# A change to a kernel

A Trainium2 kernel in raw Bass. Each change is traced through the code before it is run; then its result is given, and at the end why.

## The inputs

From the reference program:

~~~python
kernel_name = 'mk_gnn_preln_d4_gnn_r64_e9a030'
~~~

The reference program's inputs, by name, type and shape:

~~~text
x: float32 [100000, 128]
src: int32 [25000]
dst: int32 [25000]
edge_attr_128: float32 [25000, 128]
edge_attr_2: float32 [25000, 2]
L0_gnn_W_gea: float32 [128, 128]
L0_gnn_W_lin: float32 [128, 128]
L0_gnn_gamma: float32 [128]
L0_gnn_beta: float32 [128]
L1_gnn_W_lin: float32 [128, 128]
L1_gnn_att: float32 [4, 32]
L1_gnn_W_eb: float32 [4, 1]
L1_gnn_bias: float32 [128]
L1_gnn_W_res: float32 [128, 128]
L2_gnn_W: float32 [128, 384]
L3_gnn_W_l: float32 [128, 128]
L3_gnn_W_r: float32 [128, 128]
L3_gnn_b_l: float32 [128]
~~~

## The kernel

This version passes the check below. Parts that the changes do not touch are left out, as marked.

~~~python
import concourse.bass as bass
from concourse import mybir
from contextlib import ExitStack, contextmanager
f32 = mybir.dt.float32
bf16 = mybir.dt.bfloat16
i32 = mybir.dt.int32
ALU = mybir.AluOpType
ACT = mybir.ActivationFunctionType
AX = mybir.AxisListType
P = 125
J = 8
B = P * J
C = 128
# ... lines 14 to 22 left out
START = 64
FIRST = 16
# ... lines 25 to 41 left out
        self.by = {c: sum(p[3] == c for p in self.part) for c in "DA"}
        self.adders = sum(u.adds for u in units)
# ... lines 44 to 64 left out
def gnn_program(nc, x, src_pt, dst_pt, run_last, run_last_before, run_end_before, dst_next_pt, src_row, dst_row, dst_prev_row,
                edge_attr, edge_attr2_pt, w_gea, w_lin0, w_lin0_t, gamma, beta, w_lin1, att, w_eb, bias1, w_res1,
                w_self2, w_fwd2, w_bwd2, w_l3, w_r3, b_l3, out):
    N, E = x.shape[0], edge_attr.shape[0]
    NB, EIT, T = N // B, E // B, E // P
    assert NB * B == N and EIT * B == E and NB == 4 * EIT
    CW = C + 1
    PE_, DV, AC, GP, SP_ = nc.tensor, nc.vector, nc.scalar, nc.gpsimd, nc.sync
    def dram(name, shape, dt=f32):
        return nc.dram_tensor(name, shape, dt, kind="Internal").ap()
    slot_of = dram("slot_of", [N, 1], i32)
# ... lines 76 to 80 left out
    proj1 = dram("proj1", [2 * E, C])
# ... lines 82 to 84 left out
    fwd2 = dram("fwd2", [2 * E, C])
# ... lines 86 to 89 left out
    proj3 = dram("proj3", [2 * E, C])
# ... lines 91 to 101 left out
        sem = nc.alloc_semaphore(name)
# ... lines 103 to 105 left out
    used, fresh, primed = [], [], []
    def sem_of(ctx, name):
        return ctx.enter_context(cleared_semaphore(name))
    def dma_sem(ctx, name):
        sem = sem_of(ctx, name)
        fresh.remove(sem)
        primed.append(sem)
        return sem
    def prime(pool):
        for sem in primed:
# ... lines 116 to 120 left out
        for n, sem in enumerate(fresh):
# ... lines 122 to 124 left out
    def clear_semaphores():
        nc.clear_and_free_semaphores(used)
# ... lines 127 to 141 left out
    src_i = keep("src_i", [P, T], i32)
    dst_i = keep("dst_i", [P, T], i32)
# ... lines 144 to 148 left out
    lead_i = keep("lead_i", [P, T], i32)
    again = keep("again", [P, T])
    once_i = keep("once_i", [P, T], i32)
    slot_e = keep("slot_e", [P, T], i32)
    slot_v = keep("slot_v", [P, T], i32)
    reduced = keep("reduced", [P, T])
    slot_s = keep("slot_s", [P, T], i32)
    slot_d = keep("slot_d", [P, T], i32)
# ... lines 157 to 160 left out
    with ExitStack() as ctx:
        def tile(name, shape, dt=f32):
            return ctx.enter_context(nc.sbuf_tensor(name, shape, dt))
        nxt = tile("nxt", [P, T], i32)
        firsts, last = tile("firsts", [P, T], i32), tile("last", [P, EIT], i32)
# ... lines 166 to 177 left out
        after, after_col = tile("after", [1, EIT + 1]), tile("after_col", [EIT, 1])
        g_bank, a_bank, d_bank = (ctx.enter_context(nc.psum_tensor("c_" + n, [128, 512], f32)) for n in ("g", "a", "d"))
        loaded = sem_of(ctx, "c_loaded")
        dve = sem_of(ctx, "c_dve_step")
        idn = sem_of(ctx, "c_ident")
        moved = sem_of(ctx, "c_bias_moved")
        zset = sem_of(ctx, "c_zero_set")
        parted, kept = sem_of(ctx, "c_boundaries_found"), sem_of(ctx, "c_boundaries_stored")
        cleared, scanned, turned = sem_of(ctx, "c_next_cleared"), sem_of(ctx, "c_scanned"), sem_of(ctx, "c_turned")
# ... lines 187 to 213 left out
        def _(pool):
            GP.memset(ident[:, :], 0.0).then_inc(idn, 1)
# ... lines 216 to 218 left out
            GP.memset(later_tile[:, :], 1.0).then_inc(idn, 1)
# ... lines 220 to 222 left out
            GP.iota(slot_v[:, :], [[P, T]], base=E, channel_multiplier=1).then_inc(idn, 1)
            GP.iota(slot_e[:, :], [[P, T]], base=0, channel_multiplier=1).then_inc(idn, 1)
# ... lines 225 to 240 left out
        def _(v):
# ... lines 242 to 294 left out
            step(DV.tensor_copy(slot_d.rearrange("p (i j) -> p j i", j=J),
# ... lines 296 to 304 left out
        def _(a):
            a.wait_ge(zset, START + 1)
            for name in ("l1", "l3"):
# ... lines 308 to 314 stand in the diff
            for back, _, _, what in steps:
                if 0 <= n - back < count:
                    what(eng, n - back)
# ... lines 318 to 323 stand in the diff
                    what(eng, i - back if back else i)
        for n in range(end, count + last):
            peeled(n)
    class Stage:
        def __init__(self, ctx, tag, units, when=None, period=None, gram_bank=None, banks=4):
# ... lines 329 to 332 left out
            self.period = period or len(units)
# ... lines 334 to 336 left out
            s = lambda n: sem_of(ctx, f"{tag}_{n}")
# ... lines 338 to 357 left out
        def stats(self, v, i, k):
# ... lines 359 to 362 left out
            v.wait_ge(self.s_norm, i * (2 * n) + (2 * b + 2 - back * 2 * n + START))
            if self.u[k].ready:
                self.u[k].ready(v, i)
            for j in range(J):
                last = DV.bn_stats(st[:, j, :], x[:, j, :])
            last.then_inc(self.s_step, 1)
# ... lines 369 to 382 left out
        def coef(self, v, i, k):
            sm, n, u = self.sm[k % NST], self.plan.n, self.u[k]
            if u.known:
                b, back = self.plan.user(k, NST)
                v.wait_ge(self.s_norm, i * (2 * n) + (2 * b + 2 - back * 2 * n + START))
# ... lines 388 to 401 left out
        def norm(self, a, i, k):
# ... lines 403 to 406 left out
            if self.u[b].adds:
                a.wait_ge(self.s_xh, i * pl.adders + (pl.added(b) - back * pl.adders + START))
            scale, shift = self.factors(k)
            for j in range(J):
                ins = AC.activation(h[:, j, 0:C], self.u[k].x[:, j, :], ACT.Relu, scale=scale[:, j:j + 1],
                                    bias=shift[:, j:j + 1])
                if j % HALF == HALF - 1:
                    ins.then_inc(self.s_norm, 1)
        def turn(self, pe, i, k):
            pl, u, h = self.plan, self.u[k], self.h[k % NH]
            for half in range(2):
                pe.wait_ge(self.s_norm, START + i * (2 * pl.n) + 2 * k + half + 1)
# ... lines 419 to 456 left out
        def part(self, eng, i, k, half, q):
            n = self.plan.index(k, half, q)
            eng.wait_ge(self.s_mm, START + i * self.plan.parts + n + 1)
            return self.mm[n % self.banks][0:P, :].rearrange("p (j c) -> p j c", c=C)
        def vector(self, ends={}, at={}):
            steps = []
# ... lines 463 to 469 left out
        def scalar(self, ends={}, at={}):
            steps = []
# ... lines 472 to 479 left out
        def tensor(self, at={}):
            steps = []
# ... lines 482 to 491 left out
    class Tick:
# ... lines 493 to 511 left out
        def place(self, stage, at, before=None, back=1):
# ... lines 513 to 516 left out
        def end(self, v, i, layer):
# ... lines 518 to 524 left out
            if layer == 0:
                v.wait_ge(s.s_norm, START + i * (2 * s.plan.n) + 2 * k + 2)
                DV.tensor_tensor(xl[1][:, :, :], self.x0[:, :, :], s.h[k % NH][:, :, 0:C], ALU.add).then_inc(s.s_xh, 1)
                v.wait_ge(s.s_xh, START + i * s.plan.adders + s.plan.added(k))
# ... lines 529 to 540 left out
        def load(self, sp, i):
            s = self.stage
            wait_sp(sp, s.s_xh, i * s.plan.adders + (s.plan.added(self.k[0]) - s.plan.adders + START))
# ... lines 544 to 550 left out
        def moves(self, at={}):
            s = self.stage
            steps = [(s.when[self.k[0]] + 3 - s.period, 0, self.load)]
            last = at.get("store", (s.when[self.k[3]] + 3, 0))
            return steps + ([(*last, self.store)] if self.s_stored is not None else [])
    def wait_sw(pool, sem, value):
        pool.wait_ge(sem, value)
        pool.sem_inc(pool_passed, 1)
# ... lines 559 to 561 left out
    def gather(to, table, index):
        return GP.indirect_dma_start(out=to, out_offset=None, in_=table,
                                     in_offset=bass.IndirectOffsetOnAxis(ap=index, axis=0))
    def scatter(table, index, of, limit):
        return GP.indirect_dma_start(out=table, out_offset=bass.IndirectOffsetOnAxis(ap=index, axis=0), in_=of,
                                     in_offset=None, bounds_check=limit, oob_is_err=False)
# ... lines 568 to 573 left out
    class Chain:
        def __init__(self, sem, steps):
            self.sem, self.steps, self.n, self.i, self.eng = sem, steps, 0, None, None
        def start(self, eng, i):
            assert self.n in (0, self.steps), self.n
            self.eng, self.i, self.n = eng, i, 0
            return self.step
        def step(self, ins):
            self.n += 1
            assert self.n <= self.steps
            ins.then_inc(self.sem, 1)
# ... lines 585 to 591 stand in the diff
            self.V, self.width, self.drow, self.s_row = V, width, drow, s_row
            self.carry_bank, self.banks = carry_bank, banks
            per = 512 // width
# ... lines 595 to 597 left out
            s = lambda n: sem_of(ctx, f"{tag}_run_{n}")
            self.S, self.ends = t("S", [rows, J, P]), t("ends", [P, J * R])
            self.on, self.kept, self.total = t("on", [R, R]), t("kept", [R, width]), t("total", [P, J, width])
            if drow is not None:
                self.d8 = t("d8", [P + 1, J], i32)
            self.s_eq, self.s_step = s("equalities_ready"), s("step")
            self.s_carry, self.s_kept, self.s_sum, self.s_total = s("carry_in_psum"), s("carry_kept"), s("sum_in_psum"), s("sum_kept")
# ... lines 605 to 608 left out
        def load(self, sp, i):
            wait_sp(sp, self.s_sum, START + i * self.n)
# ... lines 611 to 618 left out
        def equalities(self, v, i):
            step = self.ch.start(v, i)
            v.wait_ge(self.s_sum, START + i * self.n)
# ... lines 622 to 627 left out
        def carry(self, pe, i):
            pe.wait_ge(self.s_eq, START + i + 1)
            pe.wait_ge(self.s_kept, START + i)
# ... lines 631 to 634 left out
        def keep_carry(self, a, i):
            a.wait_ge(self.s_carry, START + i + 1)
            self.moved(a, i)
            AC.activation(self.kept[:, :], self.carry_bank[0:R, :], ACT.Copy).then_inc(self.s_kept, 1)
        def move_carry(self, sp, i):
            wait_sp(sp, self.s_sum, START + i * self.n)
            wait_sp(sp, self.s_kept, START + i + 1)
            sp.dma_start(self.V[P:P + 1, :, :], self.kept[0:J, :]).then_inc(self.s_tail, 16)
        def moved(self, eng, i):
            eng.wait_ge(self.s_tail, START + i * 16)
# ... lines 645 to 647 left out
        def sums(self, *gs):
            def do(pe, i):
# ... lines 650 to 653 left out
                for g in gs:
# ... lines 655 to 659 left out
                    ins.then_inc(self.s_sum, 1)
            return do
        def keep_sums(self, *gs):
            def do(a, i):
                for g in gs:
                    a.wait_ge(self.s_sum, i * self.n + (g + 1 + START))
# ... lines 666 to 668 left out
        def used(self, eng, i):
            eng.wait_ge(self.s_sum, START + i * self.n)
        def ready(self, eng, i, g=None):
            g = self.n - 1 if g is None else g
            eng.wait_ge(self.s_total, i * self.n + (g + 1 + START))
    with ExitStack() as ctx:
        tile = lambda n, s, d=f32: ctx.enter_context(nc.sbuf_tensor("A_" + n, s, d))
        xu, xv = tile("xu", [P, J, C]), tile("xv", [P, J, C])
# ... lines 677 to 679 left out
        s_u, s_v = dma_sem(ctx, "A_src_rows"), dma_sem(ctx, "A_dst_rows")
        s_xg = [sem_of(ctx, f"A_x_block{n}") for n in range(4)]
        uU = Unit("U", xu, [("lin0", None, "A"), ("gea", None, "D")], adds=True,
                  ready=lambda v, i: v.wait_ge(s_u, FIRST + i * (16 * J) + 16 * J))
        uV = Unit("V", xv, [("lin0", None, "A")], adds=True,
                  ready=lambda v, i: v.wait_ge(s_v, FIRST + i * (16 * J) + 16 * J))
# ... lines 686 to 689 left out
        kU, kV, kG = 0, 2, (1, 3, 4, 5)
        st = Stage(ctx, "A", [uU, grams[0], uV, *grams[1:]], gram_bank=gram_bank, banks=3)
        pl = st.plan
# ... lines 693 to 697 left out
        drow, srow = tile("drow", [P + 1, B], i32), tile("srow", [P, B], i32)
# ... lines 699 to 703 left out
        hh = tile("hh", [P, J, C])
        none = tile("none", [P, 2 * CW])
# ... lines 706 to 713 stand in the diff
        counting = Chain(sem_of(ctx, "A_counting_step"), 2)
        s_once, s_cnt = sem_of(ctx, "A_once_ready"), sem_of(ctx, "A_later_counted")
        s_eqst = sem_of(ctx, "A_equalities_stored")
        s_last = sem_of(ctx, "A_last_slots_moved")
        runs = Runs(ctx, "A", V_all, 2 * C, s_dr, c_bank[:, 0:2 * C], [t_bank], drow=drow, stored=s_eqst)
        s_ag, s_both, s_crd = sem_of(ctx, "A_conv_ready"), sem_of(ctx, "A_conv_plus_y_ready"), sem_of(ctx, "A_corrections_read")
# ... lines 720 to 727 stand in the diff
        block = ctx.enter_context(nc.Block())
        @block.gpsimd
        def _(pool):
            GP.memset(upper[:, :], 1.0).then_inc(s_upper, 1)
            pool.wait_ge(s_upper, START + 1)
# ... lines 733 to 767 stand in the diff
            sp.dma_start(last_slot_row[:, :], slot_d[P - 1:P, :]).then_inc(s_last, 16)
            share = back.rearrange("(p r) c -> p (r c)", p=P)
# ... lines 770 to 781 left out
            def load_targets(sp, i):
                wait_sp(sp, runs.s_eq, START + i)
                sp.dma_start(drow[:, :], bcast_row(dst_row, i, P + 1)).then_inc(s_dr, 16)
# ... lines 785 to 787 left out
            def load_block(n):
                def do(sp, i):
                    wait_sp(sp, st.s_norm, i * (2 * pl.n) + (2 * kG[n] + 2 - 2 * pl.n + START))
# ... lines 791 to 793 left out
            def store_sum(k, n):
                def do(sp, i):
                    wait_sp(sp, st.s_xh, START + i * 2 + n)
                    split_load(sp, own(a0[k], i), a0b[k], s_sta[k])
                return do
            def store_y(sp, i):
                wait_sp(sp, st.s_done["A"], i * pl.by["A"] + pl.taken("A", kU))
# ... lines 801 to 819 left out
        def _(v):
# ... lines 821 to 825 left out
            for n in range(NH):
                last = DV.memset(st.h[n][:, :, C:CW], 1.0)
            last.then_inc(s_set, 1)
            v.wait_ge(s_upper, START + 2)
            def repeats(v, i):
# ... lines 831 to 841 left out
                DV.scalar_tensor_tensor(out=once_i[:, bass.ds(i * J, J)], in0=again[:, bass.ds(i * J, J)],
                                        scalar=float(N), in1=s8[:, :], op0=ALU.mult, op1=ALU.add).then_inc(s_once, 1)
            def add_h(v, i, k, to, x_, s_stored):
                v.wait_ge(s_stored, START + i * 32)
                v.wait_ge(st.s_norm, START + i * (2 * pl.n) + 2 * k + 2)
                DV.tensor_tensor(to[:, :, :], x_[:, :, :], st.h[k % NH][:, :, 0:C], ALU.add).then_inc(st.s_xh, 1)
# ... lines 848 to 871 left out
            def finish(v, i):
# ... lines 873 to 876 left out
                v.wait_ge(st.s_done["A"], i * pl.by["A"] + pl.taken("A", kV))
# ... lines 878 to 889 left out
        def _(a):
            a.wait_ge(s_set, START + 1)
# ... lines 892 to 895 left out
            def take_u(a, i):
                a.wait_ge(s_sty["S"], START + i * 32)
# ... lines 898 to 902 left out
            def keep_sums(g):
                def do(a, i):
                    if g == 0:
                        a.wait_ge(s_ag, START + i)
                    a.wait_ge(runs.s_sum, i * runs.n + (g + 1 + START))
# ... lines 908 to 916 left out
        def _(pe):
            pe.wait_ge(s_set, START + 1)
            PE_.matmul(gram_bank[:, 0:2 * CW], none[:, 0:C], none[:, :], start=True, stop=False)
            def carry(pe, i):
                pe.wait_ge(st.s_done["D"], i * pl.by["D"] + pl.taken("D", kU, 1, 1))
# ... lines 922 to 932 left out
    with ExitStack() as ctx:
# ... lines 934 to 941 left out
        step_ = sem_of(ctx, "N_dve_step")
        s_mm, s_std, s_moved = sem_of(ctx, "N_matmul"), sem_of(ctx, "N_std"), sem_of(ctx, "N_bias_moved")
        s_full = sem_of(ctx, "N_scaled")
        s_piece = sem_of(ctx, "N_pieces")
# ... lines 946 to 1004 left out
    with ExitStack() as ctx:
        tile = lambda n, s, d=f32: ctx.enter_context(nc.sbuf_tensor("W_" + n, s, d))
        x0, final = tile("x0", [P, J, C]), tile("final", [P, J, C])
        s_x0 = sem_of(ctx, "W_x_block")
        tick = Tick(x0, final, s_x0, None, 0)
        st = Stage(ctx, "W", tick.units, period=5)
# ... lines 1011 to 1017 left out
        def _(v):
            pipeline(v, st.period, st.vector(tick.ends()), 3)
        @block.scalar
        def _(a):
            pipeline(a, st.period, st.scalar(), 3)
        @block.tensor
        def _(pe):
            pipeline(pe, st.period, st.tensor(), 3)
    with ExitStack() as ctx:
        tile = lambda n, s, d=f32: ctx.enter_context(nc.sbuf_tensor("B_" + n, s, d))
        sem = lambda n: sem_of(ctx, "B_" + n)
        x0, final = tile("x0", [P, J, C]), tile("final", [P, J, C])
        s_x0, s_fin = sem("x_block"), sem("out_stored")
        a0b = {k: tile("a0" + k, [P, J, C]) for k in "DS"}
        yb = {k: tile("y0" + k, [P, J, C]) for k in "DS"}
        pj = {k: tile("proj" + k, [P, J, C]) for k in "DS"}
# ... lines 1034 to 1048 stand in the diff
        uS = Unit("S1", a0b["S"], [("lin1", None, "A"), ("sum1", bias3["l1"], "D")],
                  ready=lambda v, i: v.wait_ge(s_x1["S"], START + i + 1))
        uT = Unit("S2", x2s, [("self2", None, "A"), ("fwd2", None, "A"), ("bwd2", None, "A")],
                  ready=lambda v, i: v.wait_ge(st.s_done["D"], i * pl.by["D"] + pl.taken("D", kS, 1, 1)))
        t3, t2, t1, t0 = tick.units
        st = Stage(ctx, "B", [uS, t3, t2, t1, uT, t0, uD])
        kS, kT, kD = 0, 4, 6
        tick.place(st, (1, 2, 3, 5))
        pl = st.plan
        start_semaphores()
        block = ctx.enter_context(nc.Block())
        @block.gpsimd
        def _(pool):
# ... lines 1062 to 1084 stand in the diff
            def load(k, unit):
                def do(sp, i):
                    wait_sp(sp, st.s_done["D"], i * pl.by["D"] + pl.taken("D", unit, 1, 1, back=1))
# ... lines 1088 to 1090 left out
            def store(k, unit):
                def do(sp, i):
                    wait_sp(sp, st.s_done["A"], i * pl.by["A"] + pl.taken("A", unit))
                    split_load(sp, rows(proj1, i, E if k == "S" else 0), pj[k], s_pst[k])
                    wait_sp(sp, st.s_done["D"], i * pl.by["D"] + pl.taken("D", unit, 1, 1))
                    if k == "S":
                        split_load(sp, own(x2t["S"], i), x2s, s_xst)
# ... lines 1098 to 1111 left out
        def _(v):
# ... lines 1113 to 1123 left out
            def end(k, unit, to, s_stored):
# ... lines 1125 to 1154 left out
    with ExitStack() as ctx:
        tile = lambda n, s, d=f32: ctx.enter_context(nc.sbuf_tensor("C_" + n, s, d))
        sem = lambda n: sem_of(ctx, "C_" + n)
# ... lines 1158 to 1160 left out
        pu, pv = tile("pu", [P, J, C]), tile("pv", [P, J, C])
# ... lines 1162 to 1174 left out
        JH = J * H
        arg, ex = tile("arg", [P, 3 * JH + H]), tile("ex", [P, 3 * JH + H])
# ... lines 1177 to 1189 stand in the diff
        s_arg, s_ex, s_V = sem("exponents_ready"), sem("exp_ready"), sem("values_ready")
        s_x2 = sem("x2_ready")
        runs = Runs(ctx, "C", V_all, CH, s_dr, r_bank[:, 64:64 + CH], [t_bank])
        s_xst, s_2st = sem("stored_x2"), [sem(f"stored_part2{n}") for n in range(3)]
        tick = Tick(x0, final, s_x0, s_fin, 3 + EIT)
        uD = Unit("D2", x2b, [("self2", None, "A"), ("fwd2", None, "A"), ("bwd2", None, "A")],
                  ready=lambda v, i: v.wait_ge(s_x2, START + i + 1))
        st = Stage(ctx, "C", tick.units + [uD], period=6, when=[0, 1, 2, 3, 5], banks=3)
        kD = 4
        tick.place(st, range(4))
        pl = st.plan
# ... lines 1201 to 1205 left out
            return pv_kept[:, bass.ds((i % 2) * J, J), :]
        @block.gpsimd
# ... lines 1208 to 1238 stand in the diff
            sp.dma_start(eb_b[:, :], w_eb.to_broadcast([P, H])).then_inc(s_con2, 16)
            def load_boundaries(sp, i):
                wait_sp(sp, s_G, START + i)
# ... lines 1242 to 1248 left out
            def store_parts(sp, i):
                for q, to in enumerate((own(self2["D"], i), rows(fwd2, i), rows(bwd2, i))):
                    wait_sp(sp, st.s_done["A"], i * pl.by["A"] + pl.taken("A", kD, 1, q))
                    split_load(sp, to, part2[q], s_2st[q])
            pipeline(sp, st.period, tick.moves() + [(3 - 6, 2.5, runs.load), (-7, 1, load_boundaries), (-1, 1.5, load_res), (4, 4.5, store_x2),
# ... lines 1254 to 1257 left out
        def _(v):
# ... lines 1259 to 1261 left out
            DV.memset(f_last[:, :], -FAR).then_inc(s_set, 1)
            v.wait_ge(s_set, START + 1)
# ... lines 1264 to 1270 left out
            def logits(v, i):
                step = ch["logits"].start(v, i)
                v.wait_ge(s_ls, START + i + 1)
                v.wait_ge(s_pu, FIRST + i * (16 * J) + 16 * J)
# ... lines 1275 to 1282 left out
            def self_logits(v, i):
                step = ch["self"].start(v, i)
                v.wait_ge(s_kept, START + i + 1)
# ... lines 1286 to 1312 left out
            def values(v, i):
# ... lines 1314 to 1320 left out
                DV.tensor_tensor(before, before, f.unsqueeze(2).to_broadcast([R, H, HC]), ALU.mult).then_inc(s_V, 1)
            def finish(v, i):
# ... lines 1323 to 1336 left out
                v.wait_ge(st.s_norm, i * (2 * pl.n) + (2 * kD + 2 - 2 * pl.n + START))
# ... lines 1338 to 1342 left out
        def _(a):
            def keep_pv(a, i):
                a.wait_ge(s_pv, FIRST + i * (16 * J) + 16 * J)
                a.wait_ge(s_x2, i + (START - 1))
                AC.activation(kept_rows(i), pv[:, :, :], ACT.Copy).then_inc(s_kept, 1)
# ... lines 1348 to 1371 left out
        def _(pe):
            pe.wait_ge(s_set, START + 1)
# ... lines 1374 to 1387 left out
            def carry(pe, i):
                pe.wait_ge(s_V, START + i + 1)
# ... lines 1390 to 1394 left out
    with ExitStack() as ctx:
        tile = lambda n, s, d=f32: ctx.enter_context(nc.sbuf_tensor("D_" + n, s, d))
        sem = lambda n: sem_of(ctx, "D_" + n)
# ... lines 1398 to 1400 left out
        fu_all, bv = tile("fu", [P + 1, J, CW]), tile("bv", [P, J, CW])
        fu = fu_all[0:P]
# ... lines 1403 to 1405 left out
        Dt, r_all = tile("Dt", [P + 2, J, CW]), tile("r_all", [T // 2, 2, CW])
        not_last, l8 = tile("not_last", [P, 1]), tile("l8", [P, J])
# ... lines 1408 to 1420 stand in the diff
        s_freed = sem("adds_passed")
        s_fu, s_rg, s_add = (dma_sem(ctx, "D_" + n) for n in ("src_rows", "last_rows", "back_added"))
        s_dr, s_sr, s_sl, s_eq = sem("dst_row"), sem("src_row"), sem("self_loaded"), sem("equalities_ready")
        s_B, s_Bs = sem("back_in_psum"), sem("back_kept")
        runs = Runs(ctx, "D", fu_all, CW, s_dr, b_bank[0][:, 2 * CW:3 * CW], [t_bank], rows=P + 2)
        s_idx, s_sum, s_sst = sem("back_index_step"), sem("self_plus_mean"), sem("stored_self")
        ticks = [Tick(x0[k], final[k], s_x0[k], s_fin[k], 3 + 2 * EIT + k, 2, f"_{k}") for k in range(2)]
        st = Stage(ctx, "D", ticks[0].units + ticks[1].units, when=[0, 1, 2, 3, 5, 6, 7, 8], period=10, banks=2)
        ticks[0].place(st, range(4), ticks[1], 1)
        ticks[1].place(st, range(4, 8), ticks[0], 0)
        pl = st.plan
# ... lines 1432 to 1435 left out
        def _(pool):
            prime(pool)
# ... lines 1438 to 1469 stand in the diff
            def load_indices(sp, i):
                wait_sp(sp, s_eq, START + i)
                sp.dma_start(srow[:, :], bcast_row(src_row, i, P)).then_inc(s_sr, 16)
            def load_rows(sp, i):
                wait_sp(sp, s_bvm, START + i * len(GROUPS))
                runs.load(sp, i)
                sp.dma_start(runs.S[P + 1:P + 2].rearrange("p j q -> p (j q)"),
# ... lines 1477 to 1481 left out
            def load_self(sp, i):
                wait_sp(sp, s_sum, START + i)
                split_load(sp, selfb, own(self2["D"], i), s_sl)
            def store_sum(sp, i):
                wait_sp(sp, s_sum, START + i + 1)
# ... lines 1487 to 1493 left out
        def _(v):
# ... lines 1495 to 1498 left out
            DV.memset(r_all[:, :, :], 1.0).then_inc(s_set, 1)
            v.wait_ge(s_set, START + 1)
# ... lines 1501 to 1503 left out
            DV.tensor_tensor(by_pair(apart), pads[:, :].unsqueeze(1).to_broadcast([P, T // 2, 2]), by_pair(slot_s),
                             ALU.subtract).then_inc(s_idx, 1)
            v.wait_ge(s_idx, START + 1)
            DV.tensor_tensor(moved_on[:, :], apart[:, :], again[:, :], ALU.mult).then_inc(s_idx, 1)
            v.wait_ge(s_idx, START + 2)
            DV.tensor_tensor(idx[:, :], moved_on[:, :], slot_s[:, :], ALU.add).then_inc(s_set, 1)
            def same_source(v, i):
# ... lines 1511 to 1523 left out
                DV.tensor_tensor(firsts(idx), hit[:, :], firsts(slot_s), ALU.add).then_inc(s_ixr, 1)
# ... lines 1525 to 1531 left out
            def finish(v, i):
# ... lines 1533 to 1540 left out
                DV.tensor_tensor(sumb[:, :, :], meanb[:, :, :], selfb[:, :, :], ALU.add).then_inc(s_sum, 1)
# ... lines 1542 to 1544 left out
        def _(a):
            def keep_first(a, i):
                a.wait_ge(s_sum, START + i)
# ... lines 1548 to 1564 left out
            a.wait_ge(s_rg, FIRST + 32)
# ... lines 1566 to 1570 left out
        def _(pe):
            pe.wait_ge(s_set, START + 1)
            def carry(pe, i):
                pe.wait_ge(s_fu, FIRST + i * (16 * J) + 16 * J)
                pe.wait_ge(s_Bs, i * len(GROUPS) + (1 - len(GROUPS) + START))
                runs.carry(pe, i)
            def targets(pe, i):
                pe.wait_ge(s_masked, START + i + 1)
                pe.wait_ge(s_dr, START + i * 32 + 32)
# ... lines 1580 to 1598 left out
            pipeline(pe, st.period, st.tensor() + [(2, -1, carry), (2, 2, runs.sums(0)), (4, -1, runs.sums(1)),
                                                   (4, 0.5, runs.sums(2)), (3, -0.5, targets), (6, -0.5, backs)])
    with ExitStack() as ctx:
        tile = lambda n, s, d=f32: ctx.enter_context(nc.sbuf_tensor("E_" + n, s, d))
        sem = lambda n: sem_of(ctx, "E_" + n)
# ... lines 1604 to 1607 left out
        x4b = {k: tile("x4" + k, [P, J, C]) for k in "DS"}
        pj = {k: tile("proj" + k, [P, J, C]) for k in "DS"}
        rc8 = {k: tile("rc8" + k, [P, J]) for k in "DS"}
        s_in = {k: sem("loaded_" + k) for k in "DS"}
        s_x3 = {k: sem("x3_ready_" + k) for k in "DS"}
# ... lines 1613 to 1620 stand in the diff
        kk = {"D": 0, "S": 1}
        pl = st.plan
        ch = {k: Chain(sem("dve_step_" + k), 4) for k in "DS"}
        start_semaphores()
        block = ctx.enter_context(nc.Block())
        @block.gpsimd
        def _(pool):
# ... lines 1628 to 1640 stand in the diff
            def load(k, base):
                def do(sp, i):
                    wait_sp(sp, s_x3[k], START + i)
# ... lines 1644 to 1647 left out
            def store(k, base):
                def do(sp, i):
                    wait_sp(sp, st.s_done["A"], i * pl.by["A"] + pl.taken("A", kk[k]))
                    split_load(sp, rows(proj3, i, base), pj[k], s_pst[k])
                    wait_sp(sp, st.s_done["D"], i * pl.by["D"] + pl.taken("D", kk[k], 1, 1))
                    if k == "D":
                        split_load(sp, own(x4[k], i), x4b[k], s_xst)
# ... lines 1655 to 1660 left out
        def _(v):
            def start(k):
                def do(v, i):
# ... lines 1664 to 1671 left out
                    v.wait_ge(st.s_norm, i * (2 * pl.n) + (2 * n + 2 - 2 * pl.n + START))
# ... lines 1673 to 1676 left out
            def end(k):
                def do(v, i):
# ... lines 1679 to 1681 left out
                    else:
                        v.wait_ge(s_out, FIRST + i * (16 * J))
# ... lines 1684 to 1688 left out
            DV.tensor_tensor(far[:, :], slot_s[:, :], slot_v[:, :], ALU.not_equal).then_inc(s_idx, 1)
            v.wait_ge(s_idx, START + 1)
            DV.scalar_tensor_tensor(out=outs[:, :], in0=far[:, :], scalar=float(N), in1=src_i[:, :],
                                    op0=ALU.mult, op1=ALU.add).then_inc(s_idx, 1)
            pipeline(v, st.period, st.vector({0: end("D"), 1: end("S")}) + [(-1, 3, start("D")), (1, 3, start("S"))])
        @block.scalar
        def _(a):
# ... lines 1696 to 1700 left out
            pipeline(a, st.period, st.scalar({0: proj("D"), 1: proj("S")}))
        @block.tensor
        def _(pe):
            pipeline(pe, st.period, st.tensor())
    with ExitStack() as ctx:
        tile = lambda n, s, d=f32: ctx.enter_context(nc.sbuf_tensor("F_" + n, s, d))
        sem = lambda n: sem_of(ctx, "F_" + n)
# ... lines 1708 to 1720 stand in the diff
        start_semaphores()
        block = ctx.enter_context(nc.Block())
        @block.gpsimd
        def _(pool):
# ... lines 1725 to 1744 stand in the diff
            def load_x4(sp, i):
                wait_sp(sp, s_res, START + i)
                split_load(sp, x4d, own(x4["D"], i), s_ld)
            pipeline(sp, 1, [(-1, 1, runs.load), (0, 0, load_x4), (0, 0.5, runs.move_carry)])
        @block.vector
        def _(v):
            runs.clear()
            DV.memset(pu[:, :, C:CW], 1.0).then_inc(s_set, 1)
            v.wait_ge(s_set, START + 1)
            def finish(v, i):
# ... lines 1755 to 1760 left out
                v.wait_ge(s_ld, START + i * 32 + 32)
                v.wait_ge(s_out, FIRST + i * (16 * J))
                DV.tensor_tensor(outb[:, :, :], meanb[:, :, :], x4d[:, :, :], ALU.add).then_inc(s_res, 1)
# ... lines 1764 to 1772 left out
        def _(pe):
            pe.wait_ge(s_set, START + 1)
            def add_up(pe, i):
                pe.wait_ge(s_pu, FIRST + i * (16 * J) + 16 * J)
# ... lines 1777 to 1801 left out
    before = np.concatenate([none, ends[:-1, J - 1]])[None, :]
# ... lines 1803 to 1821 left out
~~~

## The check

Each version is built for the chip and then run in the instruction-level simulator with its race detector on. The run must end, and the outputs must be finite and agree with the reference within bounds. A version can fail by a data race, a semaphore race, a deadlock, NaN or inf, wrong values, a read of memory that it has not written, or a refusal by the build. The simulator fills memory that was never written with NaN and refuses most reads of bytes that still belong to an earlier tile. The race detector takes semaphore waits and drains, with what follows from them, as order. Queue order serves between TensorE's matmuls and transposes, except in the row-tile case below; on another engine it does not order a compute instruction's write after an earlier compute instruction's read, whatever the distance. It also counts as data races, when nothing orders them, two engines on one PSUM bank and 32-partition quadrant, reads included; two matmuls from different row tiles of one tiling mode into one bank and quadrant; and two Pool instructions in which different Q7 cores both read or both write the same 16 partitions, the cores being counted from each operand's start partition. A wait on an engine's compute instruction covers its earlier compute instructions. Most reads of SBUF or PSUM bytes last written under another tensor's name are refused, padding included.

## Change 1, to the kernel above

~~~diff
--- before.py
+++ after.py
@@ -308,7 +308,7 @@
                 for q in range(3):
                     a.dma_start(bias3[name][q:q + 1, :], piece[name][:, q, :]).then_inc(moved, 16)
             a.wait_ge(moved, START + 16 * 6)
-    def pipeline(eng, period, steps, count=EIT, tail=0):
+    def pipeline(eng, period, steps, count=EIT, tail=0, unroll=False):
         steps = sorted(((s // period, s % period, r, what) for s, r, what in steps), key=lambda t: t[1:3])
         first, last = min(t[0] for t in steps), max(t[0] for t in steps)
         def peeled(n):
@@ -318,6 +318,8 @@
         for n in range(first, last):
             peeled(n)
         end = max(last, count + first - tail)
+        if unroll:
+            end = last
         if end > last:
             with eng.Fori(last, end) as i:
                 for back, _, _, what in steps:
@@ -585,7 +587,10 @@
             self.eng.wait_ge(self.sem, self.i * self.steps + (self.n + START))
         def passed(self, eng, i):
             eng.wait_ge(self.sem, i * self.steps + (self.steps + START))
-    NAMED = 6
+    NAMED = 4
+    NAME_AFTER = (3, 7)
+    def column(t, i, j):
+        return t[:, i * J + j:i * J + j + 1]
     class Runs:
         def __init__(self, ctx, tag, V, width, s_row, carry_bank, banks, drow=None, stored=None, rows=P + 1):
             self.stored = stored
@@ -706,8 +711,6 @@
         zero = tile("zero", [P, J * CW])
         s8, l8 = tile("s8", [P, J], i32), tile("l8", [P, J])
         later = tile("later", [P, J])
-        src8, dst8 = tile("src8", [P, J], i32), tile("dst8", [P, J], i32)
-        once8, slot8 = tile("once8", [P, NAMED], i32), tile("slot8", [P, NAMED], i32)
         s_upper, s_set = sem_of(ctx, "A_upper_set"), sem_of(ctx, "A_constants_set")
         s_gl, s_dr, s_sr = sem_of(ctx, "A_gate_loaded"), sem_of(ctx, "A_dst_row"), sem_of(ctx, "A_src_row")
         s_gate = sem_of(ctx, "A_gate_ready")
@@ -720,8 +723,7 @@
         division = [Chain(sem_of(ctx, f"A_division_step{n}"), 2) for n in range(2)]
         s_sta = {k: sem_of(ctx, "A_stored_x_plus_h_" + k) for k in "DS"}
         s_sty = {k: sem_of(ctx, "A_stored_y_" + k) for k in "DS"}
-        s_cols2 = sem_of(ctx, "A_target_columns")
-        s_cols, s_map = sem_of(ctx, "A_source_columns"), dma_sem(ctx, "A_slot_named")
+        s_map = dma_sem(ctx, "A_slot_named")
         s_gram = sem_of(ctx, "A_gram_done")
         s_zset, s_zero = sem_of(ctx, "A_zeros_set"), sem_of(ctx, "A_back_cleared")
         start_semaphores()
@@ -733,35 +735,27 @@
             GP.affine_select(out=upper[:, :], in_=upper[:, :], compare_op=ALU.is_gt, fill=0.0, base=0,
                              pattern=[[1, P]], channel_multiplier=-1).then_inc(s_upper, 1)
             prime(pool)
-            NAME_AFTER = (2, 5, 7)
             def name_slot(pool, i, n):
                 wait_sw(pool, s_map, FIRST + i * (16 * NAMED) + 16 * n)
-                scatter(slot_of[:, :], once8[:, n:n + 1], slot8[:, n:n + 1], N - 1).then_inc(s_map, 16)
+                scatter(slot_of[:, :], column(once_i, i, n), column(slot_v, i, n), N - 1).then_inc(s_map, 16)
             def fetch_sources(pool, i):
-                pool.wait_ge(s_u, FIRST + i * (16 * J))
-                GP.tensor_copy(src8[:, :], src_i[:, bass.ds(i * J, J)]).then_inc(s_cols, 1)
                 pool.wait_ge(s_once, START + i + 1)
-                pool.wait_ge(s_map, FIRST + i * (16 * NAMED))
-                GP.tensor_copy(once8[:, :], once_i[:, bass.ds(i * J, NAMED)]).then_inc(s_cols, 1)
-                GP.tensor_copy(slot8[:, :], slot_v[:, bass.ds(i * J, NAMED)]).then_inc(s_cols, 1)
-                wait_sw(pool, s_cols, START + i * 3 + 3)
-                wait_sw(pool, st.s_norm, i * (2 * pl.n) + (2 * kU + 2 - 2 * pl.n + START))
-                wait_sw(pool, st.s_xh, i * pl.adders + (START - 1))
+                if i > 0:
+                    pool.wait_ge(st.s_norm, i * (2 * pl.n) + (2 * kU + 2 - 2 * pl.n + START))
+                    pool.wait_ge(st.s_xh, i * pl.adders + (START - 1))
                 for j in range(J):
-                    gather(xu[:, j, :], x[:, :], src8[:, j:j + 1]).then_inc(s_u, 16)
+                    gather(xu[:, j, :], x[:, :], column(src_i, i, j)).then_inc(s_u, 16)
                     if j in NAME_AFTER:
                         name_slot(pool, i, NAME_AFTER.index(j))
             def fetch_targets(pool, i):
-                pool.wait_ge(s_v, FIRST + i * (16 * J))
-                GP.tensor_copy(dst8[:, :], dst_i[:, bass.ds(i * J, J)]).then_inc(s_cols2, 1)
-                wait_sw(pool, s_cols2, START + i + 1)
-                wait_sw(pool, st.s_norm, i * (2 * pl.n) + (2 * kV + 2 - 2 * pl.n + START))
-                wait_sw(pool, st.s_xh, START + i * pl.adders)
+                if i > 0:
+                    pool.wait_ge(st.s_norm, i * (2 * pl.n) + (2 * kV + 2 - 2 * pl.n + START))
+                    wait_sw(pool, st.s_xh, START + i * pl.adders)
                 for j in range(J):
-                    gather(xv[:, j, :], x[:, :], dst8[:, j:j + 1]).then_inc(s_v, 16)
+                    gather(xv[:, j, :], x[:, :], column(dst_i, i, j)).then_inc(s_v, 16)
                     if j in NAME_AFTER:
                         name_slot(pool, i, NAMED // 2 + NAME_AFTER.index(j))
-            pipeline(pool, 1, [(0, 0, fetch_sources), (0, 1, fetch_targets)])
+            pipeline(pool, 1, [(0, 0, fetch_sources), (0, 1, fetch_targets)], unroll=True)
             pool.wait_ge(s_map, FIRST + 16 * NAMED * EIT)
         @block.sync
         def _(sp):
@@ -1034,15 +1028,13 @@
         res = tile("res", [P, J, C])
         x2s = tile("x2s", [P, J, C])
         part2 = [tile(f"part2{n}", [P, J, C]) for n in range(3)]
-        lead8, slot8 = tile("lead8", [P, J], i32), tile("slot8", [P, J], i32)
         s_in = {k: sem("loaded_" + k) for k in "DS"}
         s_x1 = {k: sem("x1_ready_" + k) for k in "DS"}
         bn_step = {k: Chain(sem("bn_step_" + k), 2) for k in "DS"}
         s_pst = {k: sem("stored_proj_" + k) for k in "DS"}
         s_rst, s_xst = sem("stored_res"), sem("stored_x2")
         s_2st = [sem(f"stored_part2{n}") for n in range(3)]
-        s_cols, s_map = sem("source_columns"), dma_sem(ctx, "B_source_named")
-        s_lcols, s_lmap = sem("lead_columns"), dma_sem(ctx, "B_lead_named")
+        s_map, s_lmap = dma_sem(ctx, "B_source_named"), dma_sem(ctx, "B_lead_named")
         tick = Tick(x0, final, s_x0, s_fin, 3)
         uD = Unit("D1", a0b["D"], [("lin1", None, "A"), ("res1", bias3["l1"], "D")],
                   ready=lambda v, i: v.wait_ge(s_x1["D"], START + i + 1))
@@ -1062,23 +1054,15 @@
             prime(pool)
             LATE = J - NAMED
             def name_sources(pool, i):
-                pool.wait_ge(s_map, FIRST + i * (16 * LATE))
-                GP.tensor_copy(lead8[:, 0:LATE], once_i[:, bass.ds(i * J + NAMED, LATE)]).then_inc(s_cols, 1)
-                GP.tensor_copy(slot8[:, 0:LATE], slot_v[:, bass.ds(i * J + NAMED, LATE)]).then_inc(s_cols, 1)
-                wait_sw(pool, s_cols, START + i * 2 + 2)
                 for n in range(LATE):
                     wait_sw(pool, s_map, FIRST + i * (16 * LATE) + 16 * n)
-                    scatter(slot_of[:, :], lead8[:, n:n + 1], slot8[:, n:n + 1], N - 1).then_inc(s_map, 16)
-            pipeline(pool, 1, [(0, 0, name_sources)])
+                    scatter(slot_of[:, :], column(once_i, i, NAMED + n), column(slot_v, i, NAMED + n), N - 1).then_inc(s_map, 16)
+            pipeline(pool, 1, [(0, 0, name_sources)], unroll=True)
             pool.wait_ge(s_map, FIRST + 16 * LATE * EIT)
             def name_leads(pool, i):
-                pool.wait_ge(s_lmap, FIRST + i * (16 * J))
-                GP.tensor_copy(lead8[:, :], lead_i[:, bass.ds(i * J, J)]).then_inc(s_lcols, 1)
-                GP.tensor_copy(slot8[:, :], slot_e[:, bass.ds(i * J, J)]).then_inc(s_lcols, 1)
-                wait_sw(pool, s_lcols, START + i * 2 + 2)
                 for j in range(J):
-                    scatter(slot_of[:, :], lead8[:, j:j + 1], slot8[:, j:j + 1], N - 1).then_inc(s_lmap, 16)
-            pipeline(pool, 1, [(0, 0, name_leads)])
+                    scatter(slot_of[:, :], column(lead_i, i, j), column(slot_e, i, j), N - 1).then_inc(s_lmap, 16)
+            pipeline(pool, 1, [(0, 0, name_leads)], unroll=True)
             pool.wait_ge(s_lmap, FIRST + 16 * T)
         @block.sync
         def _(sp):
@@ -1177,13 +1161,10 @@
         den, gd, ed = (tile(n, [P, J, H]) for n in ("den", "gd", "ed"))
         resb, x2b = tile("resb", [P, J, C]), tile("x2b", [P, J, C])
         part2 = [tile(f"part2{n}", [P, J, C]) for n in range(3)]
-        src8, pu8 = tile("src8", [P, J], i32), tile("pu8", [P, J], i32)
-        ss8, sd8 = tile("ss8", [P, J], i32), tile("sd8", [P, J], i32)
         t_bank, r_bank = psum("T"), psum("R")
         l_bank = psum("L")
         s_con, s_con2, s_set = sem("att_loaded"), sem("eb_loaded"), sem("constants_set")
         s_pu, s_pv, s_slots = (dma_sem(ctx, "C_" + n) for n in ("src_rows", "dst_rows", "slots_fetched"))
-        s_cols, s_src, s_tgt = sem("slots_copied"), sem("sources_copied"), sem("targets_copied")
         s_dr, s_rl = sem("equalities_loaded"), sem("res_loaded")
         s_lg, s_ls, s_kept = sem("logits_ready"), sem("self_logits_ready"), sem("pv_kept")
         s_lT, s_lgT, s_G, s_R = sem("logits_turned"), sem("logits_row_ready"), sem("maximum_ready"), sem("maximum_turned")
@@ -1208,31 +1189,22 @@
         def _(pool):
             prime(pool)
             def target_rows(pool, i):
-                pool.wait_ge(s_pv, FIRST + i * (16 * J))
-                GP.tensor_copy(sd8[:, :], slot_d[:, bass.ds(i * J, J)]).then_inc(s_tgt, 1)
-                pool.wait_ge(s_kept, START + i)
-                wait_sw(pool, s_tgt, START + i + 1)
+                if i > 0:
+                    wait_sw(pool, s_kept, START + i)
                 for j in range(J):
-                    gather(pv[:, j, :], proj1[:, :], sd8[:, j:j + 1]).then_inc(s_pv, 16)
-            def take_slots(pool, i):
-                pool.wait_ge(s_slots, FIRST + i * (16 * J) + 16 * J)
-                wait_sw(pool, s_pu, FIRST + i * (16 * J))
-                GP.tensor_copy(pu8[:, :], ss8[:, :]).then_inc(s_cols, 1)
-                GP.tensor_copy(slot_s[:, bass.ds(i * J, J)], ss8[:, :]).then_inc(s_cols, 1)
+                    gather(pv[:, j, :], proj1[:, :], column(slot_d, i, j)).then_inc(s_pv, 16)
+            def slots_found(pool, i):
+                wait_sw(pool, s_slots, FIRST + i * (16 * J) + 16 * J)
             def find_slots(pool, i):
-                pool.wait_ge(s_slots, FIRST + i * (16 * J))
-                GP.tensor_copy(src8[:, :], src_i[:, bass.ds(i * J, J)]).then_inc(s_src, 1)
-                pool.wait_ge(s_cols, START + i * 2)
-                wait_sw(pool, s_src, START + i + 1)
                 for j in range(J):
-                    gather(ss8[:, j:j + 1], slot_of[:, :], src8[:, j:j + 1]).then_inc(s_slots, 16)
+                    gather(column(slot_s, i, j), slot_of[:, :], column(src_i, i, j)).then_inc(s_slots, 16)
             def source_rows(pool, i):
-                pool.wait_ge(s_cols, START + i * 2 + 2)
-                wait_sw(pool, s_V, START + i)
+                if i > 0:
+                    wait_sw(pool, s_V, START + i)
                 for j in range(J):
-                    gather(pu[:, j, :], proj1[:, :], pu8[:, j:j + 1]).then_inc(s_pu, 16)
-            pipeline(pool, 1, [(0, 0, target_rows), (0, 0.1, take_slots), (-1, 0.2, find_slots), (0, 0.3, source_rows)])
-            pool.wait_ge(s_cols, START + 2 * EIT)
+                    gather(pu[:, j, :], proj1[:, :], column(slot_s, i, j)).then_inc(s_pu, 16)
+            pipeline(pool, 1, [(0, 0, target_rows), (0, 0.1, slots_found), (-1, 0.2, find_slots), (0, 0.3, source_rows)],
+                     unroll=True)
         @block.sync
         def _(sp):
             sp.dma_start(att_b[:, :], att.to_broadcast([P, C])).then_inc(s_con, 16)
@@ -1408,13 +1380,10 @@
         srow = tile("srow", [P, B], i32)
         s8, rc8 = tile("s8", [P, J], i32), tile("rc8", [P, J])
         idx, apart = tile("idx", [P, T], i32), tile("apart", [P, T])
-        idx8 = tile("idx8", [P, J], i32)
-        from8 = tile("from8", [P, J], i32)
         selfb, meanb, sumb = tile("selfb", [P, J, C]), tile("meanb", [P, J, C]), tile("sumb", [P, J, C])
         GROUPS = [range(0, 2), range(2, 5), range(5, 8)]
         t_bank, b_bank = psum("T"), [psum(f"B{n}") for n in range(len(GROUPS))]
         s_set = sem("constants_set")
-        s_from, s_ix = sem("sources_copied"), sem("index_copied")
         s_bv, s_Dt, s_rr, s_lr = sem("targets_kept"), sem("target_rows_loaded"), sem("last_rows_stored"), sem("last_equalities")
         s_bvm, s_masked = sem("targets_in_psum"), sem("target_rows_masked")
         s_ixr = sem("index_ready")
@@ -1438,32 +1407,27 @@
             pool.wait_ge(s_set, START + 2)
             def sources(p):
                 def do(pool, i):
-                    if p == 0:
-                        pool.wait_ge(s_fu, FIRST + i * (16 * J))
-                        GP.tensor_copy(from8[:, :], slot_s[:, bass.ds(i * J, J)]).then_inc(s_from, 1)
-                        wait_sw(pool, s_from, START + i + 1)
+                    if p == 0 and i > 0:
                         wait_sw(pool, runs.s_sum, START + i * runs.n)
                     for j in (2 * p, 2 * p + 1):
-                        gather(fu[:, j, 0:C], fwd2[:, :], from8[:, j:j + 1]).then_inc(s_fu, 16)
+                        gather(fu[:, j, 0:C], fwd2[:, :], column(slot_s, i, j)).then_inc(s_fu, 16)
                 return do
             for h in range(2):
                 gather(r_all[:, h, 0:C], bwd2[:, :], last_slots[:, h:h + 1]).then_inc(s_rg, 16)
             def add_back(m):
                 def do(pool, i):
                     if m == 0:
-                        pool.wait_ge(s_add, FIRST + i * (16 * J))
                         wait_sw(pool, s_ixr, START + i + 1)
-                        GP.tensor_copy(idx8[:, :], idx[:, bass.ds(i * J, J)]).then_inc(s_ix, 1)
-                        wait_sw(pool, s_ix, START + i + 1)
                     wait_sw(pool, s_Bs, i * len(GROUPS) + ((2 * m + 2) // 3 + 1 + START))
                     pool.wait_ge(s_add, i * (16 * J) + (32 * m + FIRST))
                     pool.sem_inc(s_freed, 1)
                     for n in (2 * m, 2 * m + 1):
                         GP.indirect_dma_start(out=back[:, :], in_=bs[:, n, :], in_offset=None, compute_op=ALU.add,
-                                              out_offset=bass.IndirectOffsetOnAxis(ap=idx8[:, n:n + 1], axis=0))\
+                                              out_offset=bass.IndirectOffsetOnAxis(ap=column(idx, i, n), axis=0))\
                             .then_inc(s_add, 16)
                 return do
-            pipeline(pool, 4, [(p, 0, sources(p)) for p in range(4)] + [(4 + m, 1, add_back(m)) for m in range(J // 2)])
+            pipeline(pool, 4, [(p, 0, sources(p)) for p in range(4)] + [(4 + m, 1, add_back(m)) for m in range(J // 2)],
+                     unroll=True)
             pool.wait_ge(s_add, FIRST + 16 * T)
         @block.sync
         def _(sp):
@@ -1613,8 +1577,7 @@
         s_pst = {k: sem("stored_proj_" + k) for k in "DS"}
         s_xst = sem("stored_x4_D")
         outs, far = tile("outs", [P, T], i32), tile("far", [P, T])
-        put8 = tile("put8", [P, J], i32)
-        s_idx, s_put, s_out = sem("places_ready"), sem("places_copied"), dma_sem(ctx, "E_rows_written")
+        s_idx, s_out = sem("places_ready"), dma_sem(ctx, "E_rows_written")
         units = [Unit(k + "3", x3b[k], [("l3", None, "A"), ("r3", bias3["l3"], "D")],
                       ready=lambda v, i, k=k: v.wait_ge(s_x3[k], START + i + 1)) for k in "DS"]
         st = Stage(ctx, "E", units, when=[0, 2], period=4)
@@ -1628,13 +1591,10 @@
             prime(pool)
             pool.wait_ge(s_idx, START + 2)
             def put(pool, i):
-                pool.wait_ge(s_out, FIRST + i * (16 * J))
-                GP.tensor_copy(put8[:, :], outs[:, bass.ds(i * J, J)]).then_inc(s_put, 1)
-                wait_sw(pool, s_put, START + i + 1)
                 wait_sw(pool, st.s_done["D"], i * pl.by["D"] + pl.taken("D", kk["S"], 1, 1))
                 for j in range(J):
-                    scatter(out[:, :], put8[:, j:j + 1], x4b["S"][:, j, :], N - 1).then_inc(s_out, 16)
-            pipeline(pool, 1, [(0, 0, put)])
+                    scatter(out[:, :], column(outs, i, j), x4b["S"][:, j, :], N - 1).then_inc(s_out, 16)
+            pipeline(pool, 1, [(0, 0, put)], unroll=True)
             pool.wait_ge(s_out, FIRST + 16 * T)
         @block.sync
         def _(sp):
@@ -1708,13 +1668,11 @@
         pu_all = tile("pu", [P + 1, J, CW])
         pu = pu_all[0:P]
         rc8 = tile("rc8", [P, J])
-        from8, lead8 = (tile(n, [P, J], i32) for n in ("from8", "lead8"))
         x4d, meanb, outb = (tile(n, [P, J, C]) for n in ("x4d", "meanb", "outb"))
         t_banks = [ctx.enter_context(nc.psum_tensor(f"F_T{n}", [128, 512], f32)) for n in range(3)]
         c_bank = ctx.enter_context(nc.psum_tensor("F_carry", [128, 512], f32))
         s_pu, s_out = dma_sem(ctx, "F_src_rows"), dma_sem(ctx, "F_rows_written")
-        s_set, s_from, s_lead, s_dr, s_ld = (sem(n) for n in (
-            "constants_set", "slots_copied", "leads_copied", "dst_row", "x4_D_loaded"))
+        s_set, s_dr, s_ld = (sem(n) for n in ("constants_set", "dst_row", "x4_D_loaded"))
         s_res = sem("rows_ready")
         runs = Runs(ctx, "F", pu_all, CW, s_dr, c_bank[:, 0:CW], t_banks)
         ch = {n: Chain(sem("step_" + n), c) for n, c in (("finish", 3),)}
@@ -1725,20 +1683,15 @@
             prime(pool)
             pool.wait_ge(s_set, START + 1)
             def fetch(pool, i):
-                runs.used(pool, i)
-                pool.wait_ge(s_pu, FIRST + i * (16 * J))
-                GP.tensor_copy(from8[:, :], slot_s[:, bass.ds(i * J, J)]).then_inc(s_from, 1)
-                wait_sw(pool, s_from, START + i + 1)
+                if i > 0:
+                    wait_sw(pool, runs.s_sum, START + i * runs.n)
                 for j in range(J):
-                    gather(pu[:, j, 0:C], proj3[:, :], from8[:, j:j + 1]).then_inc(s_pu, 16)
+                    gather(pu[:, j, 0:C], proj3[:, :], column(slot_s, i, j)).then_inc(s_pu, 16)
             def put(pool, i):
-                pool.wait_ge(s_out, FIRST + i * (16 * J))
-                GP.tensor_copy(lead8[:, :], lead_i[:, bass.ds(i * J, J)]).then_inc(s_lead, 1)
-                wait_sw(pool, s_lead, START + i + 1)
                 wait_sw(pool, s_res, START + i + 1)
                 for j in range(J):
-                    scatter(out[:, :], lead8[:, j:j + 1], outb[:, j, :], N - 1).then_inc(s_out, 16)
-            pipeline(pool, 1, [(-1, 0, fetch), (0, 1, put)])
+                    scatter(out[:, :], column(lead_i, i, j), outb[:, j, :], N - 1).then_inc(s_out, 16)
+            pipeline(pool, 1, [(-1, 0, fetch), (0, 1, put)], unroll=True)
             pool.wait_ge(s_out, FIRST + 16 * T)
         @block.sync
         def _(sp):
~~~

### Trace

1. The hunks, in order.
 - `pipeline` gains `unroll`, which sets `end = last`.
 - `NAMED` goes from 6 to 4, with `NAME_AFTER = (3, 7)` and a new helper `column`.
 - Phase A drops `src8`, `dst8`, `once8`, `slot8`, `s_cols`, `s_cols2`. Its gathers index `src_i`/`dst_i` and its scatters index `once_i`/`slot_v`.
 - Phase B drops `lead8`, `slot8` and two semaphores.
 - Phase C gathers straight into `slot_s` and drops `ss8`, `pu8`, `sd8`, `src8` and three semaphores.
 - Phase D drops `idx8`, `from8`, `s_from`, `s_ix`.
 - Phase E drops `put8`, `s_put`.
 - Phase F drops `from8`, `lead8`, `s_from`, `s_lead`.

2. Does the unrolled `pipeline` visit every trip exactly once? The head peels `range(first, last)` and the tail peels `range(end, count + last)`, now starting at `last`. Phase C has backs -1 and 0. n=-1 runs `find_slots(0)`; n=0 runs `target_rows(0)`, `slots_found(0)`, `find_slots(1)`, `source_rows(0)`; n=EIT-1 skips `find_slots(EIT)` through `0 <= n - back < count`. Phase D has backs 0 and 1: n=0 runs the sources only, and n=EIT runs `add_back(..., EIT-1)` only. No trip is lost or doubled, and `i` is a Python integer, so `if i > 0` is decided at build.

3. Does `column` name the former elements? `t[:, i*J+j : i*J+j+1]` equals column j of the old copy of `bass.ds(i*J, J)`. The shape stays [P, 1] int32, a one-column slice as in the surviving `last_slots[:, h:h + 1]` of a gather. The operand is legal in the same form.

4. Naming counts. Sources give n=0 after j=3 and n=1 after j=7; targets give `NAMED // 2 + 0` = 2 and 3. The `s_map` waits for i=0 are 16, 32, 48, 64. For i=1, n=0 the wait is 16+64=80, which is the total after four scatters. The closing wait is 16+64*EIT, which matches. Phase B has LATE=4, columns 4..7, waits 16+64i+16n, closing at 16+64*EIT. All eight columns are covered, and `once_i` column n in A is read after `s_once >= START+i+1`. The new division between phases changes which duplicate wins across blocks. Every later user reads the winner from `slot_of`, and leads are still named after all sources by the `s_map` wait, so the map stays consistent.

5. Phase A reuse of `xu`: is the removed `s_u` wait needed? For i=1 the remaining waits are `s_norm >= 2n + 2 - 2n + START` = START+2 and `s_xh >= START+1`. The norm of U in block 0 follows its statistics, which run after `uU.ready` waited for `s_u` 16+128. So the earlier gathers have landed, and that wait has passed before new increments begin. The index source is no longer overwritten, which was the other purpose of the removed wait. `xv` follows the same path with `kV` and `s_xh >= START+2i`. For i=0 the skipped values are at or below START, so they held nothing.

6. `fetch_sources` now uses plain `pool.wait_ge` where `wait_sw` stood. The printed part of `wait_sw` is a wait followed by an increment of `pool_passed`. A plain wait right before a gather already occurs in phase D: `pool.wait_ge(s_set, START + 2)` before the `r_all` gathers. The wait itself blocks the Pool sequencer, so ordering survives. No printed line waits on `pool_passed`, so its smaller count is not seen to matter.

7. Phase B leads: with the per-block `s_lmap` wait gone, can scatters conflict? Before, eight scatters of a block already ran together; now 8*EIT do. Their correctness depends on distinct in-bounds lead targets across blocks. The same `lead_i` later scatters whole output rows, one lead per node, and the others exceed N-1. The lines computing `lead_i` are left out, so this rests on its role. The only count wait on these scatters is the total, 16+16T, which no subset can meet.

8. Phase C `slot_s`: who writes before the first read? `find_slots(0)` writes columns 0..7. `slots_found(0)` waits for 16+128, the full count, which the Trainium skill on DMA gives as the proof of landing. `find_slots(1)` then writes columns 8..15 while `source_rows(0)` reads 0..7: disjoint. Its increments start after the wait for block 0. The last block is also waited for, so phase D reads settled bytes although the closing `s_cols` wait went.

9. Phase C `pv` and `pu`. `target_rows(1)` waits `s_kept >= START+1`, and `keep_pv(0)` first waited `s_pv` 144. `source_rows(1)` waits `s_V >= START+1`, which comes after `logits` waited `s_pu` 144. Both the buffer and the semaphore are thereby ordered without the removed waits.

10. Phase D sources. `sources(0)` for i=1 waits `s_sum` at START+n; PE's `carry` waited `s_fu` 144 before those sums, so the old rows landed. For `add_back`, `s_ixr >= START+i+1` precedes reading `idx` block i, and m=0 keeps `s_add >= 128i+16`. Could the in-flight DMA meet a later DVE write of `idx`? `same_source` writes `firsts(idx)`; the definition of `firsts` is left out. The per-block count of `s_ixr` indicates its own block's columns, so no conflict is shown.

11. Phase E: `put(1)` waits for the finished S part of block 1. `end("S")` for block 1 waited `s_out >= 144` before filling `x4b["S"]`, so increments stay separated. `outs` is complete at `s_idx >= START+2`.

12. Phase F: `fetch(1)` waits `s_sum` after `add_up(0)` waited `s_pu` 144. `put(1)` waits `s_res` START+2, after DVE waited `s_out` 144. The tuple binds three names to three semaphores.

13. Does losing a wait on 16 in `s_v`, `s_u` or `s_lmap` mix priming with data? Every later wait needs the priming 16 plus all data increments, so a partial mix cannot meet it.

14. Removed tiles only free SBUF, and no printed line uses a deleted name. The riskiest access is the direct gather into `slot_s`, closed by `wait_sw(pool, s_slots, FIRST + i * (16 * J) + 16 * J)`. The remaining doubts are the left-out `firsts` and the wider overlap of lead scatters. The forecast is that the version passes.

Verdict before the run: it passes the check (chance of passing: 77 in 100).

### Result

The version passed the check.

## Why change 1 passed

A near version failed with a semaphore race:

~~~text
SemaphoreRace: Pool (I-8173) waits for semaphore $111 C_slots_fetched >= 144, which can be met by Pool (I-8102) (incremented it to 32), Pool (I-8105) (incremented it to 48), Pool (I-8108) (incremented it to 64), Pool (I-8111) (incremented it to 80), Pool (I-8114) (incremented it to 96), Pool (I-8117) (incremented it to 112), Pool (I-8120) (incremented it to 128), Pool (I-8123) (incremented it to 144) and also by Pool (I-8150) (incremented it to 160), Pool (I-8153) (incremented it to 176), Pool (I-8156) (incremented it to 192), Pool (I-8159) (incremented it to 208), Pool (I-8162) (incremented it to 224), Pool (I-8165) (incremented it to 240), Pool (I-8168) (incremented it to 256), Pool (I-817 [cut]
~~~

From that version to this one:

~~~diff
--- before.py
+++ after.py
@@ -1194,4 +1194,6 @@
                 for j in range(J):
                     gather(pv[:, j, :], proj1[:, :], column(slot_d, i, j)).then_inc(s_pv, 16)
+            def slots_found(pool, i):
+                wait_sw(pool, s_slots, FIRST + i * (16 * J) + 16 * J)
             def find_slots(pool, i):
                 for j in range(J):
@@ -1199,9 +1201,9 @@
             def source_rows(pool, i):
                 if i > 0:
-                    pool.wait_ge(s_V, START + i)
-                wait_sw(pool, s_slots, FIRST + i * (16 * J) + 16 * J)
+                    wait_sw(pool, s_V, START + i)
                 for j in range(J):
                     gather(pu[:, j, :], proj1[:, :], column(slot_s, i, j)).then_inc(s_pu, 16)
-            pipeline(pool, 1, [(0, 0, target_rows), (-1, 0.2, find_slots), (0, 0.3, source_rows)], unroll=True)
+            pipeline(pool, 1, [(0, 0, target_rows), (0, 0.1, slots_found), (-1, 0.2, find_slots), (0, 0.3, source_rows)],
+                     unroll=True)
         @block.sync
         def _(sp):
~~~

The delicate place is the wait on `s_slots` in the Pool program of phase C. `pipeline` sorts by offset, so trip 0 runs `target_rows(0)`, `slots_found(0)` at 0.1, `find_slots(1)` at 0.2 and `source_rows(0)` at 0.3. With `FIRST = 16`, `wait_sw(pool, s_slots, FIRST + i * (16 * J) + 16 * J)` asks for 144: the priming 16 plus eight gathers of 16. Placed at 0.1, it is passed before any gather of block 1 can add to the semaphore.

The near version held that wait inside `source_rows`, at 0.3, behind `find_slots(1)`. Its message shows the wait for 144 open to the increments to 32 up to 144 of block 0 and also to those to 160 up to 256 of block 1. The deciding rule behind the message is that a wait must not also be reachable by increments ordered neither after it nor after the increments it counts. The Trainium skill on DMA gives the hardware ground: two DMAs in flight on one semaphore can fill each other's count.

The wait at 0.1 also stands before `source_rows`, so `column(slot_s, i, j)` is read only after the index has landed; the near version's wait stood before those reads too. Reuse of `pu` is kept by `wait_sw(pool, s_V, START + i)`.

The trace in hindsight. The forecast was right. Step 8 decided it: the full count of 144 is waited for before `find_slots(1)` issues, which is the exact point where the near version failed. Recounted: the `s_map` waits 16, 32, 48, 64 and 80, the `s_norm` target START+2, and the 144 of `s_pu`, `s_pv` and `s_fu` all agree with the code. Step 4 (agreement of duplicates), step 6 (users of `pool_passed`), step 7 (distinct leads) and step 10 (`firsts` and the block of `s_ixr`) rested on left-out lines or a guess. The pass settles these for the check's inputs: no race was reported and the values agreed.

To carry over. When a software pipeline issues the next block's DMAs on the same semaphore, check that the wait for the current block's full count comes before those DMAs in the sorted step order, not merely before the consumer, or that those DMAs are otherwise ordered after the increments it counts.
